# A change to a kernel

A Trainium2 kernel in raw Bass. Each change is traced through the code before it is run; then its result is given, and at the end why.

## The inputs

The reference program's inputs, by name, type and shape:

~~~text
x: float32 [32, 64, 128]
ctx_1024: float32 [32, 64, 128]
L0_xattn_w_q: float32 [128, 128]
L0_xattn_w_k: float32 [128, 128]
L0_xattn_w_v: float32 [128, 128]
L0_ffn_shared_w1: float32 [512, 128]
L0_ffn_shared_w2: float32 [128, 512]
L0_ffn_experts_w1: float32 [8, 512, 128]
L0_ffn_experts_w2: float32 [8, 128, 512]
L0_ffn_gate_w: float32 [8, 128]
~~~

## The kernel

This version passes the check below. Parts that the changes do not touch are left out, as marked.

~~~python
from contextlib import ExitStack
import concourse.bass as bass
from concourse import mybir
P = 128
F32 = mybir.dt.float32
I32 = mybir.dt.int32
U32 = mybir.dt.uint32
BF16 = mybir.dt.bfloat16
ALU = mybir.AluOpType
ACT = mybir.ActivationFunctionType
AX_X = mybir.AxisListType.X
EPS = 1e-5
MASKED = -1.0e35
TAKEN = -3.0e38
RSQRT_MAGIC = float(0x5F3759DF)
THIRDS = ((0, 3), (3, 6), (6, 8))
PARTS = ((0, 6), (6, 11), (11, 16))
SHARED = (0, 1, 3, 2)
ROW = 132
NOWHERE = 1 << 20
EARLY = 15
U = 3
def expert_blocks(tokens, experts):
    return 2 * tokens // P + experts - 1
def build(nc, acts, w_small, w1_cols, w2_cols, out_rows, routed, picked):
    QUADS, _, _, QW = acts.shape
    QT = QW // P
    TILES = QUADS * QT
    D = P
    T = TILES * P
    NE = w1_cols.shape[1] - 1
    HID = w1_cols.shape[2]
    HC = HID // P
    S = 64
    GT = 8
    GROUPS = TILES // GT
    QG = GT // QT
    SCALE = 1.0 / D ** 0.5
    REGION = T + P
    BLOCKS = expert_blocks(T, NE)
    CANDIDATES = (T // P) * NE
    assert CANDIDATES == P
    TURNS = BLOCKS // U
    assert BLOCKS == TURNS * U
    with ExitStack() as ctx:
        def sb(name, shape, dt=F32):
            return ctx.enter_context(nc.sbuf_tensor(name, shape, dt))
        def sem(name):
            return ctx.enter_context(nc.semaphore(name))
        acts_sb = sb("acts_sb", [P, QUADS, 3, QW])
        def x_cols_of(q):
            return acts_sb[:, q, 0, :]
        def x_tile(i):
            return acts_sb[:, i // QT, 1, (i % QT) * D:(i % QT + 1) * D]
        def c_cols(at, n):
            return acts_sb[:, at // QW, 2, at % QW:at % QW + n]
        W_EARLY, W_ALL = 2 * D, w_small.shape[1]
        EXT = D + NE + 1
# ... lines 59 to 63 left out
        w1_sb = sb("w1_sb", [P, NE + 1, HID])
        w2_sb = sb("w2_sb", [P, NE + 1, HC, D])
        ident = sb("ident", [P, P])
        ident_b = sb("ident_b", [P, P], BF16)
# ... lines 68 to 70 left out
        before = sb("before", [P, P], BF16)
        rank_key = sb("rank_key", [P, GT, NE])
        region_start = sb("region_start", [P, GT, NE])
        slot_no = sb("slot_no", [P, BLOCKS])
        lane = sb("lane", [P, 1], I32)
        expert_no = sb("expert_no", [P, NE])
# ... lines 77 to 88 left out
        slot = sb("slot", [P, 1])
        one_hot = sb("one_hot", [P, BLOCKS])
        empty_row = sb("empty_row", [P, ROW])
        wq_c = sb("wq_c", [P, D])
# ... lines 93 to 109 left out
        newton = sb("newton", [P, GT])
        x2 = sb("x2", [P, TILES, D])
        sent = sb("sent", [P, TILES, 2, ROW])
        x2nT = sb("x2nT", [P, T])
# ... lines 114 to 128 left out
        count_f = sb("count_f", [1, NE])
        block_expert = sb("block_expert", [1, BLOCKS], I32)
        block_row = sb("block_row", [1, BLOCKS], I32)
        tail_row = sb("tail_row", [1, NE], I32)
        rows_needed = sb("rows_needed", [1, BLOCKS], I32)
        holds = sb("holds", [1, 3, BLOCKS])
        last_slot = sb("last_slot", [1, 3])
        landed_f = sb("landed_f", [1, 3, U])
# ... lines 137 to 141 left out
        half_turn = sb("half_turn", [P, TILES])
        h_sb = sb("h_sb", [P, 2, HC, QW])
        acc = sb("acc", [P, TILES, D])
        xg = sb("xg", [P, U, ROW])
        xgT = sb("xgT", [P, U, P])
        w1_blk = sb("w1_blk", [P, U, HID])
        hT = sb("hT", [P, U, HID])
        y_sb = sb("y_sb", [P, BLOCKS, D])
        goes_to = sb("goes_to", [P, BLOCKS], U32)
        row_gate = sb("row_gate", [P, BLOCKS])
        def y_quad(k, q):
            return acts_sb[:, q, 2 * k, :].rearrange("p (i d) -> p i d", d=D)
        def ps(name, shape):
            return ctx.enter_context(nc.psum_tensor(name, shape, F32))
# ... lines 156 to 158 left out
        def o_tile(i, c0, c1):
            return wide_ps[:, i // 3, (i % 3) * EXT + c0:(i % 3) * EXT + c1]
        def o_part(j0, j1, n, c0, c1):
            return wide_ps[:, j0:j1, 0:n * EXT].rearrange("p j (i e) -> p j i e", e=EXT)[:, :, :, c0:c1]
# ... lines 163 to 169 left out
        RANKS = TILES * NE
        ps_count = wide_ps[:, 2, :]
        TABLES = 2 * P
        ld_w = sem("ld_w")
        ld_w2 = sem("ld_w2")
        ld_x = [sem(f"ld_x{i}") for i in range(QUADS)]
        ld_cT = [sem(f"ld_cT{i}") for i in range(QUADS)]
        ld_shared = sem("ld_shared")
        ld_experts = sem("ld_experts")
# ... lines 179 to 197 left out
        x2nT_psum = sem("x2nT_psum")
# ... lines 199 to 210 left out
        x2n_done = sem("x2n_done")
        x2nT_done = sem("x2nT_done")
        chosen_done = sem("chosen_done")
        rank_psum = sem("rank_psum")
# ... lines 215 to 230 left out
        h_psum = sem("h_psum")
        h_sbuf = sem("h_sbuf")
        y_psum = sem("y_psum")
        acc_done = sem("acc_done")
        ld_blk = [sem(f"ld_blk{u}") for u in range(U)]
        xg_psum = sem("xg_psum")
# ... lines 237 to 240 left out
        yb_psum = sem("yb_psum")
        yb_ready = sem("yb_ready")
        yb_sent = [sem(f"yb_sent{u}") for u in range(U)]
        ld_y = [[sem(f"ld_y{k}_{j}") for j in range(3)] for k in range(2)]
        high_added = sem("high_added")
        half_turn_done = sem("half_turn_done")
        stored = sem("stored")
        dve_step = sem("dve_step")
        pool_step = sem("pool_step")
        def all_turns(eng, body, peeled=1):
            for turn in range(peeled):
                for u in range(U):
                    body(turn * U + u, turn, u)
            with eng.Fori(peeled, TURNS - 1) as turn:
                for u in range(U):
                    body(turn * U + u, turn, u)
            for u in range(U):
                body((TURNS - 1) * U + u, TURNS - 1, u)
        BACK = ((0, 2), (2, 3), (3, 4))
        results = picked.rearrange("(k p i) d -> k p i d", k=2, i=TILES)
        def fill_tails(eng, k):
            half = slice(k * NE // 2, (k + 1) * NE // 2)
            eng.wait_ge(tails_known, 1)
            _, rows = nc.values_load_multi_w_load_instructions(tail_row[0:1, half], engines=[eng.engine], min_val=P,
                                                               max_val=P + NE * REGION - P)
            for r in rows:
                eng.dma_start(routed[bass.ds(r, P), :], empty_row[:]).then_inc(tails_done[k], 16)
        block = ctx.enter_context(nc.Block())
        @block.sync
        def _(sp):
            sp.dma_start(w_sb[:, 0:W_EARLY], w_small[:, 0:W_EARLY]).then_inc(ld_w, 16)
            for g in range(GROUPS):
                quads = range(g * QG, (g + 1) * QG)
                for q in quads:
                    sp.dma_start(acts_sb[:, q, 0:2, :], acts[q, :, 0:2, :]).then_inc(ld_x[q], 16)
                    if q == 0:
                        sp.dma_start(w_sb[:, W_EARLY:W_ALL], w_small[:, W_EARLY:W_ALL]).then_inc(ld_w2, 16)
                for q in quads:
                    sp.dma_start(acts_sb[:, q, 2, :], acts[q, :, 2, :]).then_inc(ld_cT[q], 16)
            sp.dma_start(w1_sb[:, NE, :], w1_cols[:, NE, :]).then_inc(ld_shared, 16)
            sp.dma_start(w2_sb[:, NE, :, :], w2_cols[:, NE, :, :]).then_inc(ld_shared, 16)
            sp.wait_ge(route_consts, 1)
            sp.dma_start(routed[0:P, :], empty_row[:]).then_inc(spare_done, 16)
            sp.dma_start(w1_sb[:, 0:NE, :], w1_cols[:, 0:NE, :]).then_inc(ld_experts, 16)
            sp.dma_start(w2_sb[:, 0:NE, :, :], w2_cols[:, 0:NE, :, :]).then_inc(ld_experts, 16)
            fill_tails(sp, 0)
            sp.wait_ge(blocks_known, 1)
            def look_up(b):
                r = sp.value_load(block_row[0:1, bass.ds(b, 1)], min_val=0, max_val=NE * REGION)
                if isinstance(b, int) and b < EARLY:
                    return r, sp.value_load(rows_needed[0:1, b:b + 1], min_val=1, max_val=len(PARTS))
                return r, None
            ahead = [look_up(b) for b in range(2)]
            sp.wait_ge(spare_done, 16)
            for k in range(2):
                sp.wait_ge(tails_done[k], 16 * (NE // 2))
            def load_block(b, turn, u):
                first = isinstance(turn, int) and turn == 0
                r, needed = ahead[b] if first and u < 2 else look_up(b)
                if needed is not None:
                    sp.wait_ge(rows_ready, needed)
                elif isinstance(b, int) and b == EARLY:
                    sp.wait_ge(rows_ready, len(PARTS))
                if not first:
                    sp.wait_ge(w1_ready, b - U + 1)
                sp.dma_start(xg[:, u, :], routed[bass.ds(r, P), :]).then_inc(ld_blk[u], 16)
            all_turns(sp, load_block, peeled=EARLY // U + 1)
            for j, (q0, q1) in enumerate(BACK):
                counts = [sp.value_load(landed[0:1, j * U + u:j * U + u + 1], min_val=16, max_val=16 * TURNS)
                          for u in range(U)]
                for u in range(U):
                    sp.wait_ge(yb_sent[u], counts[u])
                for k in range(2):
                    sp.dma_start(acts_sb[:, q0:q1, 2 * k, :],
                                 results[k, :, q0 * QT:q1 * QT, :].rearrange("p (q i) d -> p q (i d)", i=QT)
                                 ).then_inc(ld_y[k][j], 16)
            for n, (q0, q1) in ((2, (0, 2)), (3, (3, 4)), (4, (2, 3))):
                sp.wait_ge(high_added, n)
                sp.dma_start(out_rows[:, q0 * QT:q1 * QT, :], acc[:, q0 * QT:q1 * QT, :]).then_inc(stored, 16)
            sp.wait_ge(stored, 16 * 3)
            for u in range(U):
                sp.wait_ge(yb_sent[u], 16 * TURNS)
        @block.gpsimd
        def _(pool):
            steps = [0]
            def link(ins):
                steps[0] += 1
                ins.then_inc(pool_step, 1)
                pool.wait_ge(pool_step, steps[0])
            G = nc.gpsimd
# ... lines 331 to 350 left out
            link(G.iota(region_start[:], pattern=[[0, GT], [REGION, NE]], base=P, channel_multiplier=0,
                        allow_small_or_imprecise_dtypes=True))
            link(G.iota(slot_no[:], pattern=[[1, BLOCKS]], base=1, channel_multiplier=0,
                        allow_small_or_imprecise_dtypes=True))
            link(G.iota(lane[:], pattern=[[0, 1]], base=0, channel_multiplier=1))
# ... lines 356 to 367 left out
            def inverse_root(dst, var):
                n = var.shape[1]
                link(G.tensor_scalar(var_eps[:, 0:n], var, EPS, None, ALU.add))
                return G.tensor_tensor(dst, var_eps[:, 0:n], minus_half[:, 0:n], ALU.pow)
# ... lines 372 to 376 left out
            for q in range(QG):
                tiles = slice(q * QT, (q + 1) * QT)
                pool.wait_ge(var2_first, q + 1)
                link(inverse_root(rstd2[:, tiles], mv2[:, tiles, 1]))
# ... lines 381 to 383 left out
            def send(m, i, k):
                g = i // GT
                pool.wait_ge(placed, g + 1)
                if k:
                    pool.wait_ge(copied, g + 1)
                else:
                    pool.wait_ge(x2n_done, i + 1)
                G.indirect_dma_start(routed, bass.IndirectOffsetOnAxis(place[:, i, k:k + 1].bitcast(U32), 0),
                                     sent[:, i, k, :], None).then_inc(sent_part[m], 16)
            def mark_part(m):
                i0, i1 = PARTS[m]
                pool.wait_ge(sent_part[m], 32 * (i1 - i0))
                G.memset(mark_only[:], 0.0).then_inc(rows_ready, 1)
                pool.wait_ge(rows_ready, m + 1)
# ... lines 398 to 403 left out
            mark_part(len(PARTS) - 1)
            for b in range(BLOCKS):
                turn, u = divmod(b, U)
                pool.wait_ge(yb_ready, b + 1)
                if turn:
                    pool.wait_ge(yb_sent[u], 16 * turn)
# ... lines 410 to 412 left out
        def _(pe):
            mm = nc.tensor.matmul
            def keep_busy(n):
                for _ in range(n):
                    mm(ps_t[1][:, 0:P], ident[:], ident[:], start=True, stop=True)
# ... lines 418 to 421 left out
            def project_t(q):
                pe.wait_ge(ld_x[q], 16)
                if q == 0:
                    pe.wait_ge(qkw_done, 1)
                if q >= 2:
                    pe.wait_ge(t_sbuf, q - 1)
                mm(ps_t[q % 2][:], qk_w[:], x_cols_of(q), start=True, stop=True).then_inc(t_psum, 1)
            def project_v(g, j):
                i0, i1 = (g * GT + i for i in THIRDS[j])
                pe.wait_ge(ld_cT[(i1 - 1) // QT], 16)
                if g == 0 and j == 0:
                    pe.wait_ge(vg_done, 1)
# ... lines 434 to 439 left out
                    last = mm(ps_v[g * 3 + j][:, at:at + EXT - 1], c_cols(i * P, P), wv_ext, start=True, stop=True)
                last.then_inc(v_psum, 1)
            def weigh_gates():
                pe.wait_ge(consts_done, 1)
                pe.wait_ge(ld_w2, 16)
                pe.wait_ge(qkw_done, 1)
                mm(ps_small[:, D:D + NE], centre[:], gw_sb, start=True, stop=True).then_inc(gw_psum, 1)
            def weigh_values():
                pe.wait_ge(gw_done, 1)
                mm(ps_small[:, D + NE:D + 2 * NE], wvT_sb, gw_c[:], start=True, stop=True).then_inc(vg_psum, 1)
            def gate_x(q):
                pe.wait_ge(ld_x[q], 16)
                if q == 0:
                    pe.wait_ge(gw_done, 1)
                for i in range(q * QT, (q + 1) * QT):
                    last = mm(ps_route[:, i * NE:(i + 1) * NE], acts_sb[:, q, 0, (i % QT) * P:(i % QT + 1) * P],
                              gw_c[:], start=True, stop=True)
                last.then_inc(xg_known, 1)
            def score(g):
                pe.wait_ge(t_sbuf, QG * (g + 1))
                if g:
                    pe.wait_ge(qkw_done, 1)
                    pe.wait_ge(gw_done, 1)
                    pe.wait_ge(vg_done, 1)
                for q in range(QG * g, QG * (g + 1)):
                    pe.wait_ge(ld_cT[q], 16)
                mm(ps_s[g][:], ident_b[:], causal[:].unsqueeze(1).to_broadcast([P, GT, S]), start=True, stop=False)
                for i in range(GT):
                    for b in range(2):
                        at = (g * GT + i) * P + b * S
                        last = mm(ps_s[g][b * S:(b + 1) * S, i * S:(i + 1) * S], tT[:, at:at + S],
                                  c_cols(at, S), start=False, stop=(i == GT - 1))
                last.then_inc(s_psum, 1)
            def transpose_probs(g):
                pe.wait_ge(exp_done, g + 1)
                if g:
                    pe.wait_ge(pT_done, QG * g)
                else:
                    pe.wait_ge(t_sbuf, QUADS)
                for q in range(QG):
                    for i in range(QT):
                        last = nc.tensor.transpose(ps_pT[q][:, i * P:(i + 1) * P], probs[:, g, q * QT + i, :], ident[:])
                    last.then_inc(pT_psum, 1)
            def attend(g):
                if g:
                    pe.wait_ge(o_read, g)
                else:
                    pe.wait_ge(consts_done, 1)
                for j, (i0, i1) in enumerate(THIRDS):
                    pe.wait_ge(pT_done, QG * g + (i1 - 1) // QT + 1)
                    pe.wait_ge(v_sbuf, 3 * g + j + 1)
                    if g:
                        pe.wait_ge(x2_done, 3 * (g - 1) + j + 1)
                    for i in range(i0, i1):
                        last = mm(o_tile(i, 0, EXT), pT[:, i, :], v_sb[:, g * GT + i, :], start=True, stop=True)
                    last.then_inc(o_psum, 1)
            def transpose_x2n(g, q):
                if g:
                    pe.wait_ge(x2nT_done, QG * (g - 1) + q + 1)
                elif q == 0:
                    pe.wait_ge(pT_done, QUADS)
                for i in range(QT):
                    pe.wait_ge(x2n_done, g * GT + q * QT + i + 1)
                    last = nc.tensor.transpose(ps_x2nT[q][:, i * P:(i + 1) * P],
                                               sent[:, g * GT + q * QT + i, 0, 0:D], ident[:])
                last.then_inc(x2nT_psum, 1)
            def rank(g):
                pe.wait_ge(chosen_done, g + 1)
                if g:
                    pe.wait_ge(rank_read, g)
                at = RANKS
                mm(ps_route[:, at:at + GT * NE], before[:], chosen[:, g * GT:(g + 1) * GT, :], start=True, stop=False)
                for t in range((g + 1) * GT - 1):
                    i = max(t + 1 - g * GT, 0)
                    last = mm(ps_route[:, at + i * NE:at + GT * NE], ones_b[:],
                              chosen[:, t:t + 1, :].to_broadcast([P, GT - i, NE]), start=False,
                              stop=(t == (g + 1) * GT - 2))
                last.then_inc(rank_psum, 1)
            def count():
                pe.wait_ge(o_read, GROUPS)
                mm(ps_count[:, 0:TILES * NE], ones_b[:], chosen[:], start=True, stop=True).then_inc(count_psum, 1)
            def number_slots():
                pe.wait_ge(valid_known, 1)
                mm(ps_count[:, P:P + 1], before[:], valid_b[:], start=True, stop=True).then_inc(slot_psum, 1)
            def tabulate():
                pe.wait_ge(one_hot_known, 1)
                for j in range(6):
                    at = TABLES + j * BLOCKS
                    last = mm(ps_count[0:1, at:at + BLOCKS], cand[:, j:j + 1], one_hot[:], start=True, stop=True)
                last.then_inc(table_psum, 1)
            def up(n, c0, c1):
                q = SHARED[n]
                if n == 0 and c0 == 0:
                    pe.wait_ge(ld_shared, 32)
                    pe.wait_ge(v_sbuf, 3 * GROUPS)
                if c0 == 0:
                    pe.wait_ge(x2nT_done, q + 1)
                    if n == QUADS - 1:
                        pe.wait_ge(hT_done, BLOCKS)
                for c in range(c0, c1):
                    m = n * HC + c
                    if m >= 2:
                        pe.wait_ge(h_sbuf, m - 1)
                    mm(ps_up[m % 2][:], w1_sb[:, NE, c * P:(c + 1) * P], x2nT[:, q * QW:(q + 1) * QW],
                       start=True, stop=True).then_inc(h_psum, 1)
            def down(n, i0, i1):
                pe.wait_ge(h_sbuf, HC * (n + 1))
                if n == 2:
                    pe.wait_ge(acc_done, 1)
                elif n == 0:
                    pe.wait_ge(x2_done, 3 * GROUPS)
                    pe.wait_ge(o_read, GROUPS)
                for i in range(i0, i1):
                    for c in range(HC):
                        last = mm(ps_y[n][:, i * D:(i + 1) * D], h_sb[:, n % 2, c, i * P:(i + 1) * P],
                                  w2_sb[:, NE, c, :], start=(c == 0), stop=(c == HC - 1))
                if i1 == QT:
                    last.then_inc(y_psum, 1)
            def down_by_chunk(n):
                for c in range(HC):
                    pe.wait_ge(h_sbuf, HC * n + c + 1)
                    for i in range(QT):
                        last = mm(ps_y[n][:, i * D:(i + 1) * D], h_sb[:, n % 2, c, i * P:(i + 1) * P],
                                  w2_sb[:, NE, c, :], start=(c == 0 and i == 0), stop=(c == HC - 1 and i == QT - 1))
                last.then_inc(y_psum, 1)
            keep_busy(1)
            weigh_gates()
            project_t(0)
            gate_x(0)
            project_t(1)
            weigh_values()
            gate_x(1)
            score(0)
            project_t(2)
            project_t(3)
            project_v(0, 0)
            score(1)
            transpose_probs(0)
            project_v(0, 1)
            project_v(0, 2)
            attend(0)
            gate_x(2)
            gate_x(3)
            transpose_probs(1)
            for j in range(3):
                project_v(1, j)
            attend(1)
            rank(0)
            transpose_x2n(0, 0)
            up(0, 0, 2)
            transpose_x2n(0, 1)
            up(0, 2, HC)
            up(1, 0, HC)
            down(0, 0, 3)
            rank(1)
            count()
            down(0, 3, QT)
            transpose_x2n(1, 0)
            transpose_x2n(1, 1)
            down(1, 0, 1)
            number_slots()
            down(1, 1, 2)
            tabulate()
            down(1, 2, QT)
            up(2, 0, HC)
            down(2, 0, 2)
            def turn_rows(b, turn, u):
                pe.wait_ge(ld_blk[u], 16 * (turn + 1))
                if not (isinstance(b, int) and b == 0):
                    pe.wait_ge(xgT_done, b)
                nc.tensor.transpose(ps_xg[:, 0:P], xg[:, u, 0:D], ident[:]).then_inc(xg_psum, 1)
            def block_up(b, u):
                pe.wait_ge(w1_ready, b + 1)
                for c in range(HC):
                    last = mm(ps_hT[u][:, c * P:(c + 1) * P], w1_blk[:, u, c * P:(c + 1) * P], xgT[:, u, :],
                              start=True, stop=True)
                last.then_inc(hT_psum, 1)
            def block_down(b, turn, u):
                e = pe.value_load(block_expert[0:1, bass.ds(b, 1)], min_val=0, max_val=NE)
                pe.wait_ge(hT_done, b + 1)
                if isinstance(b, int) and b == 0:
                    pe.wait_ge(acc_done, QUADS - 1)
                if not (isinstance(turn, int) and turn == 0):
                    pe.wait_ge(yb_ready, b - U + 1)
                for c in range(HC):
                    last = mm(ps_yb[u][:, 0:D], hT[:, u, c * P:(c + 1) * P],
                              w2_sb[:, bass.ds(e, 1), c, :].rearrange("p a d -> p (a d)"),
                              start=(c == 0), stop=(c == HC - 1))
                last.then_inc(yb_psum, 1)
            turn_rows(0, 0, 0)
            turn_rows(1, 0, 1)
            down(2, 2, QT)
            pe.wait_ge(waits_known, 1)
            pe.wait_ge(ld_experts, 32)
            block_up(0, 0)
            def block(b, turn, u):
                last_turn = isinstance(b, int)
                if not last_turn or b + 2 < BLOCKS:
                    turn_rows(b + 2, turn + (u + 2) // U, (u + 2) % U)
                if not last_turn or b + 1 < BLOCKS:
                    block_up(b + 1, (u + 1) % U)
                block_down(b, turn, u)
            all_turns(pe, block)
            up(QUADS - 1, 0, HC)
            down_by_chunk(QUADS - 1)
        @block.scalar
        def _(act):
            A = nc.scalar.activation
            act.wait_ge(qkw_psum, 1)
            A(qk_w[:], ps_small[:, 0:D], ACT.Copy, scale=SCALE).then_inc(qkw_done, 1)
            def evacuate_t(q):
                act.wait_ge(t_psum, q + 1)
                A(tT[:, q * QW:(q + 1) * QW], ps_t[q % 2][:], ACT.Copy).then_inc(t_sbuf, 1)
            def evacuate_v(g, j):
                n, (i0, i1) = 3 * g + j, THIRDS[j]
                act.wait_ge(v_psum, n + 1)
                A(v_sb[:, g * GT + i0:g * GT + i1, 0:EXT - 1],
                  ps_v[n][:, 0:(i1 - i0) * (EXT - 1)].rearrange("p (i e) -> p i e", e=EXT - 1),
                  ACT.Copy).then_inc(v_sbuf, 1)
            def softmax_exp(g):
                act.wait_ge(s_ready, g + 1)
                if g == 0:
                    act.wait_ge(probs_clear, 1)
                for b in range(2):
                    rows = slice(b * S, (b + 1) * S)
                    last = A(probs[rows, g, :, b * S:(b + 1) * S], s_sb[rows, g, :, :], ACT.Exp)
                last.then_inc(exp_done, 1)
            def evacuate_pT(g):
                for q in range(QG):
                    act.wait_ge(pT_psum, QG * g + q + 1)
                    if g and q == 0:
                        act.wait_ge(o_psum, 3 * g)
                    A(pT[:, q * QT:(q + 1) * QT, :], ps_pT[q][:].rearrange("p (i q) -> p i q", i=QT),
                      ACT.Copy).then_inc(pT_done, 1)
            def normalise(g, q):
                act.wait_ge(norm2_known[g], 1 if g else q + 1)
                for i in range(g * GT + q * QT, g * GT + (q + 1) * QT):
                    A(sent[:, i, 0, 0:D], x2[:, i, :], ACT.Identity, bias=shift2[:, i:i + 1],
                      scale=rstd2[:, i:i + 1]).then_inc(x2n_done, 1)
            def evacuate_x2nT(g, q):
                n = QG * g + q
                act.wait_ge(x2nT_psum, n + 1)
                A(x2nT[:, n * QW:(n + 1) * QW], ps_x2nT[q][:], ACT.Copy).then_inc(x2nT_done, 1)
            def hidden(n, c0, c1):
                for c in range(c0, c1):
                    act.wait_ge(h_psum, HC * n + c + 1)
                    if n >= 2 and c == 0:
                        act.wait_ge(y_psum, n - 1)
                    A(h_sb[:, n % 2, c, :], ps_up[(n * HC + c) % 2][:], ACT.Silu).then_inc(h_sbuf, 1)
            act.wait_ge(gw_psum, 1)
            A(gw_c[:], ps_small[:, D:D + NE], ACT.Copy).then_inc(gw_done, 1)
            evacuate_t(0)
            evacuate_t(1)
            act.wait_ge(vg_psum, 1)
            A(wv_gw, ps_small[:, D + NE:D + 2 * NE], ACT.Copy).then_inc(vg_done, 1)
            evacuate_t(2)
            evacuate_t(3)
            act.wait_ge(consts_done, 1)
            softmax_exp(0)
            evacuate_v(0, 0)
            evacuate_pT(0)
            evacuate_v(0, 1)
            evacuate_v(0, 2)
            softmax_exp(1)
            evacuate_pT(1)
            for j in range(3):
                evacuate_v(1, j)
            def gate_turn(g):
                tiles = slice(g * GT, (g + 1) * GT)
                act.wait_ge(dm_done, g + 1)
                A(half_turn[:, tiles], dm[:, tiles], ACT.Tanh, scale=0.5).then_inc(half_turn_done, 1)
            act.wait_ge(route_consts, 1)
            normalise(0, 0)
            evacuate_x2nT(0, 0)
            A(table_loaded[:], ident[0:1, 0:1], ACT.Silu)
            gate_turn(0)
            normalise(0, 1)
            hidden(0, 0, 2)
            evacuate_x2nT(0, 1)
            hidden(0, 2, HC)
            hidden(1, 0, 2)
            normalise(1, 0)
            normalise(1, 1)
            hidden(1, 2, HC)
            gate_turn(1)
            evacuate_x2nT(1, 0)
            evacuate_x2nT(1, 1)
            fill_tails(act, 1)
            hidden(2, 0, HC)
            def block_hidden(b, turn, u):
                act.wait_ge(hT_psum, b + 1)
                A(hT[:, u, :], ps_hT[u][:], ACT.Silu).then_inc(hT_done, 1)
            all_turns(act, block_hidden)
            hidden(QUADS - 1, 0, HC)
        @block.vector
        def _(dve):
            steps = [0]
            def link(ins):
                steps[0] += 1
                ins.then_inc(dve_step, 1)
                dve.wait_ge(dve_step, steps[0])
            V = nc.vector
            def rsqrt(dst, var, y, v):
                link(V.tensor_scalar(v, var, EPS, None, ALU.add))
                link(V.tensor_scalar(dst.bitcast(I32), v.bitcast(I32), 1, None, ALU.logical_shift_right))
                link(V.tensor_scalar(dst.bitcast(I32), dst.bitcast(I32), -1.0, RSQRT_MAGIC, ALU.mult, ALU.add))
                for _ in range(3):
                    link(V.tensor_tensor(y, v, dst, ALU.mult))
                    link(V.scalar_tensor_tensor(y, y, -0.5, dst, ALU.mult, ALU.mult))
                    link(V.scalar_tensor_tensor(dst, y, 1.5, dst, ALU.add, ALU.mult))
            def statistics(src, mv, tiles):
                for i in tiles:
                    last = V.bn_stats(stat[:, i, :], src(i))
                link(last)
                for i in tiles:
                    last = V.bn_aggr(mv[:, i, :], stat[:, i, :])
                return last
            def statistics1(q):
                dve.wait_ge(ld_x[q], 16)
                last = statistics(x_tile, mv1, range(q * QT, (q + 1) * QT))
                if q % QG == QG - 1:
                    last.then_inc(var1_known, 1)
            def softmax(g):
                dve.wait_ge(s_psum, g + 1)
                scores = ps_s[g][:].rearrange("p (i s) -> p i s", s=S)
                link(V.reduce_max(s_max[:], scores, AX_X))
                V.tensor_tensor(s_sb[:, g, :, :], scores, s_max[:].unsqueeze(2).to_broadcast([P, GT, S]),
                                ALU.subtract).then_inc(s_read, 1)
                dve.wait_ge(s_read, g + 1)
                dve.wait_ge(norm1_known, g + 1)
                V.tensor_tensor(s_sb[:, g, :, :], s_sb[:, g, :, :],
                                rstd1[:, g * GT:(g + 1) * GT].unsqueeze(2).to_broadcast([P, GT, S]),
                                ALU.mult).then_inc(s_ready, 1)
            def residual(g):
                for j, (i0, i1) in enumerate(THIRDS):
                    dve.wait_ge(o_psum, 3 * g + j + 1)
                    link(V.reciprocal(rsum[:, i0:i1], o_part(j, j + 1, i1 - i0, EXT - 1, EXT)[:, 0, :, 0]))
                    for i in range(i0, i1):
                        last = V.scalar_tensor_tensor(x2[:, g * GT + i, :], o_tile(i, 0, D), rsum[:, i:i + 1],
                                                      x_tile(g * GT + i), ALU.mult, ALU.add)
                    last.then_inc(x2_done, 1)
            def statistics2(g):
                dve.wait_ge(x2_done, 3 * (g + 1))
                if g:
                    statistics(lambda i: x2[:, i, :], mv2, range(GT, TILES)).then_inc(var2_known, 1)
                    return
                for q in range(QG):
                    statistics(lambda i: x2[:, i, :], mv2, range(q * QT, (q + 1) * QT)).then_inc(var2_first, 1)
            def norm2(g):
                tiles = slice(g * GT, (g + 1) * GT)
                dve.wait_ge(var2_known, 1)
                rsqrt(rstd2[:, tiles], mv2[:, tiles, 1], newton[:], ve[:])
                V.scalar_tensor_tensor(shift2[:, tiles], mv2[:, tiles, 0], -1.0, rstd2[:, tiles], ALU.mult,
                                       ALU.mult).then_inc(norm2_known[g], 1)
            def logits_of(g):
                for j0, j1, n in ((0, 2, 3), (2, 3, 2)):
                    i0, i1 = j0 * 3, j0 * 3 + (j1 - j0) * n
                    last = V.tensor_tensor(
                        logits[:, i0:i1, :].rearrange("p (j i) e -> p j i e", i=n), o_part(j0, j1, n, D, D + NE),
                        rsum[:, i0:i1].rearrange("p (j i) -> p j i", i=n).unsqueeze(3).to_broadcast(
                            [P, j1 - j0, n, NE]), ALU.mult)
                last.then_inc(o_read, 1)
                dve.wait_ge(o_read, g + 1)
                dve.wait_ge(xg_known, QUADS)
                x_part = ps_route[:, g * GT * NE:(g + 1) * GT * NE].rearrange("p (i e) -> p i e", e=NE)
                link(V.tensor_tensor(logits[:], logits[:], x_part, ALU.add))
            def wide(a):
                return a.unsqueeze(2).to_broadcast([P, GT, NE])
            def mark(one_hot, values, top, key):
                link(V.tensor_tensor(tmp[:], values, wide(top), ALU.is_equal))
                link(V.tensor_tensor(tmp[:], tmp[:], rank_key[:], ALU.mult))
                link(V.reduce_max(key, tmp[:], AX_X))
                link(V.tensor_tensor(one_hot, tmp[:], wide(key), ALU.is_equal))
            def choose(g):
                tiles = slice(g * GT, (g + 1) * GT)
                link(V.reduce_max(m1[:], logits[:], AX_X))
                mark(first[:], logits[:], m1[:], key1[:])
                link(V.scalar_tensor_tensor(rest[:], first[:], TAKEN, logits[:], ALU.mult, ALU.add))
                link(V.reduce_max(m2[:], rest[:], AX_X))
                mark(second[:], rest[:], m2[:], key2[:])
                V.tensor_tensor(chosen[:, tiles, :], first[:], second[:], ALU.add).then_inc(chosen_done, 1)
                V.tensor_tensor(dm[:, tiles], m2[:], m1[:], ALU.subtract)
                link(V.tensor_tensor(best_is_low[:, tiles], key1[:], key2[:], ALU.is_gt))
            def gate_arguments(g):
                tiles = slice(g * GT, (g + 1) * GT)
                link(V.tensor_scalar(low_side[:], best_is_low[:, tiles], -2.0, 1.0, ALU.mult, ALU.add))
                link(V.tensor_tensor(dm[:, tiles], dm[:, tiles], low_side[:], ALU.mult))
                dve.wait_ge(norm2_known[g], 1 if g else QG)
                V.tensor_tensor(dm[:, tiles], dm[:, tiles], rstd2[:, tiles], ALU.mult).then_inc(dm_done, 1)
            def put_gates(g):
                tiles = slice(g * GT, (g + 1) * GT)
                dve.wait_ge(half_turn_done, g + 1)
                V.tensor_scalar(sent[:, tiles, 0, D + 1], half_turn[:, tiles], 0.5, 0.5, ALU.mult, ALU.add)
                V.tensor_scalar(sent[:, tiles, 1, D + 1], half_turn[:, tiles], -0.5, 0.5, ALU.mult,
                                ALU.add).then_inc(placed, 1)
            def assign(g):
                dve.wait_ge(rank_psum, g + 1)
                ranks = ps_route[:, RANKS:RANKS + GT * NE].rearrange("p (i e) -> p i e", e=NE)
                V.tensor_tensor(rest[:], ranks, region_start[:], ALU.add).then_inc(rank_read, 1)
                dve.wait_ge(rank_read, g + 1)
                tiles = slice(g * GT, (g + 1) * GT)
                link(V.tensor_tensor(tmp[:], chosen[:, tiles, :], rest[:], ALU.mult))
                V.reduce_max(place_high[:], tmp[:], AX_X)
                link(V.reduce_sum(place_sum[:], tmp[:], AX_X))
                V.tensor_copy(place[:, tiles, 1], place_high[:])
                V.tensor_tensor(place[:, tiles, 0], place_sum[:], place_high[:], ALU.subtract)
            def add_results(k, q, base=acc):
                dve.wait_ge(ld_y[k][max(q - 1, 0)], 16)
                tiles = slice(q * QT, (q + 1) * QT)
                return V.tensor_tensor(acc[:, tiles, :], base[:, tiles, :], y_quad(k, q), ALU.add)
            def copy_rows(g):
                tiles = slice(g * GT, (g + 1) * GT)
                dve.wait_ge(x2n_done, GT * (g + 1))
                V.tensor_copy(sent[:, tiles, 1, 0:D], sent[:, tiles, 0, 0:D]).then_inc(copied, 1)
            def know_candidates():
                dve.wait_ge(route_consts, 1)
                V.tensor_scalar(own_expert_i[:], lane[:], NE - 1, None, ALU.bitwise_and)
                link(V.tensor_scalar(own_start_i[:], lane[:], 3, 7, ALU.logical_shift_right, ALU.logical_shift_left))
                V.tensor_copy(own_start[:], own_start_i[:])
                link(V.tensor_copy(cand[:, 1:2], own_expert_i[:]))
                V.tensor_scalar(own_end[:], own_start[:], float(P), None, ALU.add)
                V.tensor_scalar(own_mask[:], expert_no[:], cand[:, 1:2], None, ALU.is_equal)
                link(V.tensor_scalar(slot[:], cand[:, 1:2], float(REGION), float(P), ALU.mult, ALU.add))
                V.tensor_tensor(cand[:, 0:1], slot[:], own_start[:], ALU.add).then_inc(own_known, 1)
            def plan_blocks():
                dve.wait_ge(count_psum, 1)
                dve.wait_ge(own_known, 1)
                counts = ps_count[:, 0:TILES * NE].rearrange("p (i e) -> p i e", e=NE)
                V.tensor_tensor(own[:], counts, own_mask[:].unsqueeze(1).to_broadcast([P, TILES, NE]), ALU.mult)
                link(V.reduce_sum(count_f[:], ps_count[0:1, 0:TILES * NE].rearrange("p (i e) -> p e i", e=NE), AX_X))
                V.tensor_tensor(tail_row[:], count_f[:], region_start[0:1, 0, :], ALU.add).then_inc(tails_known, 1)
                link(V.reduce_sum(per_tile[:], own[:], AX_X))
                link(V.tensor_tensor_scan(upto[:], ones16[:], per_tile[:], 0.0, ALU.mult, ALU.add))
                V.tensor_scalar(valid_b[:], upto[:, TILES - 1:TILES], own_start[:, 0:1], None, ALU.is_gt
                                ).then_inc(valid_known, 1)
                link(V.tensor_scalar(cand[:, 3:6], upto[:, 7:TILES:4], own_start[:, 0:1], None, ALU.is_gt))
                link(V.tensor_scalar(slot[:], upto[:, TILES - 1:TILES], own_end[:, 0:1], None, ALU.min))
                link(V.tensor_scalar(late[:], upto[:, 5:11:5], slot[:, 0:1], None, ALU.is_lt))
                link(V.reduce_sum(cand[:, 2:3], late[:], AX_X))
                dve.wait_ge(slot_psum, 1)
                link(V.tensor_scalar(slot[:], ps_count[:, P:P + 1], 1.0, cand[:, 5:6], ALU.add, ALU.mult))
                V.tensor_scalar(one_hot[:], slot_no[:], slot[:, 0:1], None, ALU.is_equal).then_inc(one_hot_known, 1)
            def read_tables():
                dve.wait_ge(table_psum, 1)
                def table(j):
                    return ps_count[0:1, TABLES + j * BLOCKS:TABLES + (j + 1) * BLOCKS]
                V.tensor_scalar(rows_needed[:], table(2), 1.0, None, ALU.add)
                V.tensor_copy(block_expert[:], table(1))
                V.tensor_copy(block_row[:], table(0)).then_inc(blocks_known, 1)
                slots = slot_no[0:1, :].unsqueeze(1).to_broadcast([1, 3, BLOCKS])
                flags = ps_count[0:1, TABLES + 3 * BLOCKS:TABLES + 6 * BLOCKS].rearrange("p (k b) -> p k b", b=BLOCKS)
                link(V.tensor_tensor(holds[:], flags, slots, ALU.mult))
                link(V.reduce_max(last_slot[:], holds[:], AX_X))
                link(V.tensor_tensor(holds[:], slots, last_slot[:].unsqueeze(2).to_broadcast([1, 3, BLOCKS]), ALU.is_le))
                link(V.reduce_sum(landed_f[:], holds[:].rearrange("p k (t u) -> p k u t", u=U), AX_X))
                V.tensor_scalar(landed[:], landed_f[:].rearrange("p k u -> p (k u)"), 16.0, 16.0, ALU.mult,
                                ALU.max).then_inc(waits_known, 1)
            def add_shared(n, base=x2):
                dve.wait_ge(y_psum, n + 1)
                q = SHARED[n]
                tiles = slice(q * QT, (q + 1) * QT)
                return V.tensor_tensor(acc[:, tiles, :], ps_y[n].rearrange("p (i d) -> p i d", i=QT),
                                       base[:, tiles, :], ALU.add)
            V.memset(probs[:], 0.0).then_inc(probs_clear, 1)
            dve.wait_ge(ld_w, 16)
            link(statistics(lambda i: wq_sb, mv1, range(1)))
            V.tensor_scalar(wq_c[:], wq_sb, mv1[:, 0, 0:1], None, ALU.subtract).then_inc(wq_centred, 1)
            dve.wait_ge(wq_centred, 1)
            statistics1(0)
            statistics1(1)
            know_candidates()
            statistics1(2)
            softmax(0)
            statistics1(3)
            softmax(1)
            residual(0)
            statistics2(0)
            logits_of(0)
            dve.wait_ge(route_consts, 1)
            choose(0)
            gate_arguments(0)
            assign(0)
            put_gates(0)
            residual(1)
            statistics2(1)
            norm2(1)
            copy_rows(0)
            logits_of(1)
            choose(1)
            gate_arguments(1)
            assign(1)
            put_gates(1)
            plan_blocks()
            read_tables()
            copy_rows(1)
            for n in range(QUADS - 2):
                add_shared(n).then_inc(acc_done, 1)
            dve.wait_ge(blocks_known, 1)
            dve.wait_ge(ld_experts, 32)
            def expert_of(b):
                return V.value_load(block_expert[0:1, bass.ds(b, 1)], min_val=0, max_val=NE)
            def stage(b, u, e):
                dve.wait_ge(xg_psum, b + 1)
                V.tensor_copy(xgT[:, u, :], ps_xg[:, 0:P]).then_inc(xgT_done, 1)
                V.tensor_copy(w1_blk[:, u, :], w1_sb[:, bass.ds(e, 1), :].rearrange("p a h -> p (a h)"))
                V.tensor_copy(row_gate[:, bass.ds(b, 1)], xg[:, u, D + 1:D + 2])
                V.tensor_copy(goes_to[:, bass.ds(b, 1)], xg[:, u, D:D + 1].bitcast(U32)).then_inc(w1_ready, 1)
            def result(b, turn, u):
                dve.wait_ge(yb_psum, b + 1)
                gate = row_gate[:, bass.ds(b, 1)]
                V.tensor_scalar(y_sb[:, bass.ds(b, 1), :].rearrange("p a d -> p (a d)"), ps_yb[u][:, 0:D], gate, None,
                                ALU.mult).then_inc(yb_ready, 1)
            stage(0, 0, expert_of(0))
            stage(1, 1, expert_of(1))
            add_shared(QUADS - 2).then_inc(acc_done, 1)
            def block(b, turn, u):
                more = not isinstance(b, int) or b + 2 < BLOCKS
                if more:
                    e = expert_of(b + 2)
                if not isinstance(b, int) or b > 0:
                    result(b - 1, turn if u else turn - 1, (u - 1) % U)
                if more:
                    stage(b + 2, (u + 2) % U, e)
            all_turns(dve, block)
            result(BLOCKS - 1, TURNS - 1, U - 1)
            dve.wait_ge(acc_done, QUADS - 1)
            dve.wait_ge(waits_known, 1)
            for q in range(2):
                link(add_results(0, q))
                add_results(1, q).then_inc(high_added, 1)
            link(add_results(0, 2, x2))
            link(add_results(1, 2))
            link(add_results(0, 3))
            add_results(1, 3).then_inc(high_added, 1)
            add_shared(QUADS - 1, acc).then_inc(high_added, 1)
def kernel(x, ctx_1024, L0_xattn_w_q, L0_xattn_w_k, L0_xattn_w_v, L0_ffn_shared_w1, L0_ffn_shared_w2,
           L0_ffn_experts_w1, L0_ffn_experts_w2, L0_ffn_gate_w):
    import numpy as np
    import concourse.bacc as bacc
    from concourse.bass_utils import run_bass_kernel_spmd
    B, S, D = x.shape
    tiles = B * S // P
    QW = 4 * P
    quads = B * S // QW
    HID = L0_ffn_shared_w1.shape[0]
    NE = L0_ffn_gate_w.shape[0]
    w1 = np.concatenate([np.asarray(L0_ffn_experts_w1), np.asarray(L0_ffn_shared_w1)[None]])
    w2 = np.concatenate([np.asarray(L0_ffn_experts_w2), np.asarray(L0_ffn_shared_w2)[None]])
    laid_out = {
        "acts": np.stack([np.asarray(x).reshape(quads, QW, D).transpose(0, 2, 1),
                          np.asarray(x).reshape(quads, QW // P, P, D).transpose(0, 2, 1, 3).reshape(quads, P, QW),
                          np.asarray(ctx_1024).reshape(quads, QW, D).transpose(0, 2, 1)], axis=2),
        "w_small": np.concatenate([np.asarray(L0_xattn_w_q).T, np.asarray(L0_xattn_w_k).T,
                                   np.asarray(L0_xattn_w_v).T, np.asarray(L0_ffn_gate_w).T,
                                   np.asarray(L0_xattn_w_v)], axis=1),
        "w1_cols": w1.transpose(2, 0, 1),
        "w2_cols": w2.transpose(2, 0, 1).reshape(HID // P, P, NE + 1, D).transpose(1, 2, 0, 3),
    }
    nc = bacc.Bacc("TRN2", target_bir_lowering=False, num_devices=1)
    arrays, args = {}, []
    for name, a in laid_out.items():
        arrays[name] = np.ascontiguousarray(a)
        args.append(nc.dram_tensor(name, a.shape, mybir.dt.from_np(a.dtype), kind="ExternalInput").ap())
    args.append(nc.dram_tensor("out_rows", (P, tiles, D), F32, kind="ExternalOutput").ap())
    args.append(nc.dram_tensor("routed", (NE * (B * S + P) + P, ROW), F32, kind="Internal").ap())
    args.append(nc.dram_tensor("picked", (2 * B * S, D), F32, kind="Internal").ap())
    build(nc, *args)
    r = run_bass_kernel_spmd(nc, [arrays], core_ids=[0])
    return np.ascontiguousarray(r.results[0]["out_rows"].transpose(1, 0, 2)).reshape(B, S, D)
~~~

## The check

Each version is built for the chip and then run in the instruction-level simulator with its race detector on. The run must end, and the outputs must be finite and agree with the reference within bounds. A version can fail by a data race, a semaphore race, a deadlock, NaN or inf, wrong values, a read of memory that it has not written, or a refusal by the build. The simulator fills memory that was never written with NaN and refuses most reads of bytes that still belong to an earlier tile.

## Change 1, to the kernel above

~~~diff
--- before.py
+++ after.py
@@ -534,7 +534,7 @@
                     pe.wait_ge(v_sbuf, 3 * GROUPS)
                 if c0 == 0:
                     pe.wait_ge(x2nT_done, q + 1)
-                    if n == QUADS - 1:
+                    if n == QUADS - 2:
                         pe.wait_ge(hT_done, BLOCKS)
                 for c in range(c0, c1):
                     m = n * HC + c
@@ -545,7 +545,7 @@
             def down(n, i0, i1):
                 pe.wait_ge(h_sbuf, HC * (n + 1))
                 if n == 2:
-                    pe.wait_ge(acc_done, 1)
+                    pe.wait_ge(yb_ready, BLOCKS)
                 elif n == 0:
                     pe.wait_ge(x2_done, 3 * GROUPS)
                     pe.wait_ge(o_read, GROUPS)
@@ -601,8 +601,6 @@
             down(1, 1, 2)
             tabulate()
             down(1, 2, QT)
-            up(2, 0, HC)
-            down(2, 0, 2)
             def turn_rows(b, turn, u):
                 pe.wait_ge(ld_blk[u], 16 * (turn + 1))
                 if not (isinstance(b, int) and b == 0):
@@ -618,7 +616,7 @@
                 e = pe.value_load(block_expert[0:1, bass.ds(b, 1)], min_val=0, max_val=NE)
                 pe.wait_ge(hT_done, b + 1)
                 if isinstance(b, int) and b == 0:
-                    pe.wait_ge(acc_done, QUADS - 1)
+                    pe.wait_ge(acc_done, QUADS - 2)
                 if not (isinstance(turn, int) and turn == 0):
                     pe.wait_ge(yb_ready, b - U + 1)
                 for c in range(HC):
@@ -626,9 +624,10 @@
                               w2_sb[:, bass.ds(e, 1), c, :].rearrange("p a d -> p (a d)"),
                               start=(c == 0), stop=(c == HC - 1))
                 last.then_inc(yb_psum, 1)
+            pe.wait_ge(x2nT_done, QUADS)
             turn_rows(0, 0, 0)
             turn_rows(1, 0, 1)
-            down(2, 2, QT)
+            pe.wait_ge(h_sbuf, HC * (QUADS - 2))
             pe.wait_ge(waits_known, 1)
             pe.wait_ge(ld_experts, 32)
             block_up(0, 0)
@@ -640,7 +639,10 @@
                     block_up(b + 1, (u + 1) % U)
                 block_down(b, turn, u)
             all_turns(pe, block)
-            up(QUADS - 1, 0, HC)
+            up(QUADS - 2, 0, HC)
+            up(QUADS - 1, 0, 2)
+            down(QUADS - 2, 0, QT)
+            up(QUADS - 1, 2, HC)
             down_by_chunk(QUADS - 1)
         @block.scalar
         def _(act):
@@ -725,11 +727,11 @@
             evacuate_x2nT(1, 0)
             evacuate_x2nT(1, 1)
             fill_tails(act, 1)
-            hidden(2, 0, HC)
             def block_hidden(b, turn, u):
                 act.wait_ge(hT_psum, b + 1)
                 A(hT[:, u, :], ps_hT[u][:], ACT.Silu).then_inc(hT_done, 1)
             all_turns(act, block_hidden)
+            hidden(QUADS - 2, 0, HC)
             hidden(QUADS - 1, 0, HC)
         @block.vector
         def _(dve):
@@ -951,7 +953,6 @@
                                 ALU.mult).then_inc(yb_ready, 1)
             stage(0, 0, expert_of(0))
             stage(1, 1, expert_of(1))
-            add_shared(QUADS - 2).then_inc(acc_done, 1)
             def block(b, turn, u):
                 more = not isinstance(b, int) or b + 2 < BLOCKS
                 if more:
@@ -962,15 +963,16 @@
                     stage(b + 2, (u + 2) % U, e)
             all_turns(dve, block)
             result(BLOCKS - 1, TURNS - 1, U - 1)
-            dve.wait_ge(acc_done, QUADS - 1)
+            dve.wait_ge(acc_done, QUADS - 2)
             dve.wait_ge(waits_known, 1)
             for q in range(2):
                 link(add_results(0, q))
                 add_results(1, q).then_inc(high_added, 1)
             link(add_results(0, 2, x2))
             link(add_results(1, 2))
-            link(add_results(0, 3))
-            add_results(1, 3).then_inc(high_added, 1)
+            link(add_results(0, 3, x2))
+            link(add_results(1, 3))
+            add_shared(QUADS - 2, acc).then_inc(high_added, 1)
             add_shared(QUADS - 1, acc).then_inc(high_added, 1)
 def kernel(x, ctx_1024, L0_xattn_w_q, L0_xattn_w_k, L0_xattn_w_v, L0_ffn_shared_w1, L0_ffn_shared_w2,
            L0_ffn_experts_w1, L0_ffn_experts_w2, L0_ffn_gate_w):
~~~

### Trace

1. Inventory, in diff order.
- `up`: the wait `hT_done >= BLOCKS` moves from n == 3 to n == 2 (banks `ps_up`).
- `down`: n == 2 waits `yb_ready >= BLOCKS` instead of `acc_done >= 1` (bank `ps_y[2]`).
- PE prologue: `up(2, 0, HC)` and `down(2, 0, 2)` leave.
- `block_down`, b == 0: `acc_done` threshold 3 becomes 2.
- PE before the blocks: new wait `x2nT_done >= 4`; `down(2, 2, QT)` becomes a wait `h_sbuf >= 2 * HC`.
- PE tail: `up(2)`, `up(3, 0, 2)`, `down(2)`, `up(3, 2, HC)`, `down_by_chunk(3)`.
- ACT: `hidden(2)` moves behind `block_hidden`.
- DVE: `add_shared(2)` with its `acc_done` leaves the prologue; the final wait drops to 2; quad 3 starts from `x2`, and `add_shared(2, acc)` now carries `high_added`.

2. Constants. `CANDIDATES == P` with 16 tiles gives NE = 8. BLOCKS = 2·2048/128 + 7 = 39, U = 3, TURNS = 13. QUADS = 4, QT = 4, QG = 2, SHARED = (0, 1, 3, 2). HC = HID // P = 512 / 128 = 4. The PSUM names `ps_y`, `ps_up`, `ps_hT`, `ps_yb`, `ps_xg` are bound in omitted lines, so aliasing has to be inferred from the waits.

3. Removed PE work and the waits that went with it. The old `up(2)` waited `x2nT_done >= SHARED[2] + 1 = 4`, and `down(2, 0, 2)` waited `h_sbuf >= 12`. Could `turn_rows(0)` now write a bank still being read by ACT? `pe.wait_ge(x2nT_done, QUADS)` stands before it, so all four x2nT evacuations are complete. `down(1, 0, 1)` earlier on PE waited `h_sbuf >= 8`, and only m = 0..7 of `ps_up` have been written by then. Both sources of older contents in the four upper banks are therefore drained. `block_up(0)` stands behind the same two facts plus the explicit `h_sbuf >= 8`.

4. `block_down(0)` with `acc_done >= 2`. The earlier value 3 covered the read of `ps_y[2]`, which has not been written at this point. `ps_y[0]` and `ps_y[1]` are read by `add_shared(n)` for n in range(2), giving exactly 2. The read of the count bank is covered by `pe.wait_ge(waits_known, 1)`. Nothing else in these banks is outstanding.

5. Does any waiter still need `acc_done` 3? The printed waiters are `block_down` (2), DVE's final wait (2), and formerly `down(2)`, now rewritten. The omitted lines of the Pool block cannot be checked. No printed wait is left unsatisfied.

6. PE tail, `up(2)`. At c0 == 0 it waits `x2nT_done >= 4` and `hT_done >= 39`. The last `hT_done` means ACT has read every `ps_hT`. PE's own `w1_ready >= 39` in `block_up(38)` stands after DVE's copy from `ps_xg`, since `w1_ready` is incremented by a later instruction of the FIFO DVE queue. So `ps_up` is free whichever of those banks it shares. m = 8 waits `h_sbuf >= 7`, m = 11 waits 10: each bank's occupant two chunks earlier has been read.

7. ACT side. After 39 `block_hidden` calls, `hidden(2)` waits `h_psum >= 9..12`, and at c == 0 `y_psum >= 1`, so `down(0)` has finished with `h_sb[:, 0]`. `hidden(3)` waits `y_psum >= 2`, met by `down(1)`, for `h_sb[:, 1]`. It does not overwrite the half which `down(2)` reads.

8. Could the interleaving deadlock? `up(3, 0, 2)`: m = 12 waits `h_sbuf >= 11`, m = 13 waits 12; both come from `hidden(2)`, which has all its input from `up(2)`. `down(2)` waits `h_sbuf >= 12` and `yb_ready >= 39`; the 39th is `result(38)` on DVE, which precedes DVE's waits on `ld_y` and `y_psum`. `up(3, 2, HC)` at m = 14 waits `h_sbuf >= 13`, coming from `hidden(3)` chunk 0, whose `y_psum >= 2` was met long before. No cycle forms. The split `up(3, 2, HC)` has c0 = 2 and skips the header waits, but `up(2)` and `up(3, 0, 2)` already made them.

9. `down(2)` into `ps_y[2]`. If this bank is one of the `ps_yb`, every reader has finished at `yb_ready >= 39`. If it shares with `ps_y[0]`, `acc_done >= 2` from `block_down(0)` covers that. Each tile's `start=(c == 0)` clears bits over the bank, as the Trainium skill's PSUM page states, but the previous tile's sum is complete by then and data is not cleared. `y_psum` reaches 3 at i1 == QT.

10. Can `down_by_chunk(3)` collide with DVE reading `ps_y[2]`? The same PSUM page says a TensorE write against a VectorE read in one bank and quadrant is an error. This would need `ps_y[3]` to sit in `ps_y[2]`'s bank. In the passing code, `down_by_chunk(3)` had no wait on the last results: PE knew only `yb_ready >= 36` from `block_down(38)`, while results 36 to 38 were still unordered with it. So `ps_y[3]` is outside the `ps_yb` banks. The earlier `acc_done >= 3` before the first block write points to `ps_y[2]` lying inside them. The two are then different banks, though the binding itself is in omitted lines. The other writers running at that time, `up(3, 2, HC)`, use `ps_up`, which the passing code ran under `hT_done` alone, so those are not `ps_yb` either.

11. DVE prologue without `add_shared(2)`. The lost `y_psum >= 3` wait: does a later stage depend on it? `stage(2)` writes slot 2 for the first time. `stage(3)` reuses slot 0 after `result(0)` in block(1), which waits `yb_psum >= 1`; that `block_down(0)` followed `block_up(0)` on PE, whose matmuls complete in program order per the Trainium skill's TensorE page. The reuse is ordered without the lost wait.

12. Final sums. Quads 0 and 1: base `acc` from `add_shared(0)`, `add_shared(1)`, covered by `acc_done >= 2`; `high_added` reaches 2. Quad 2: `x2` + y0, linked, + y1, linked. Quad 3: `add_results(0, 3, x2)` linked, `add_results(1, 3)` linked, then `add_shared(2, acc)` with q = SHARED[2] = 3, giving 3. Then `add_shared(3, acc)`, q = 2, giving 4. Quad 3's `acc` is no longer pre-written, and the new base `x2` is written by `residual` and never overwritten. Each quad receives x2, the shared result and both expert results once.

13. Stores. SP expects 2 → quads 0–1, 3 → quad 3, 4 → quad 2, matching step 12. `ld_y[k][max(q - 1, 0)]` gives entry 2 for quad 3, which BACK's (3, 4) fills. Writes to quad 2 do not touch the bytes of the quad 3 store.

14. Weighing. No fault follows from the printed lines. The riskiest new access is `down(2)` writing a result bank after the loop; `pe.wait_ge(yb_ready, BLOCKS)` closes it. The remaining uncertainty is the omitted bank bindings in step 10. The forecast is that the version passes.

Verdict before the run: it passes the check (chance of passing: 88 in 100).

### Result

The version passed the check. It also gave the right result on a Trainium2 chip.

## Why change 1 passed

A near version failed with a data race:

~~~text
PsumBankConflict: PSUM bank conflict (core 0): PE WRITE(bank0) and the earlier Activation READ(bank0) both use PSUM bank 0, partitions 0-31, and nothing orders them: the earlier instruction is Activation instruction #51 and engine PE is only synchronized with Activation instructions through #50.
Prior Instruction I-2137 : ACT Activation wait:S[x2nT_psum]>=3 out=[dt.float32@x2nT_set+1024:[[2048, 128], [1, 512]]] in=[dt.float32@bank0_set:[[512, 128], [1, 512]], 0, 1, 0] func=ActivationFunctionType.Copy  update:S[x2nT_done]++1
[cut]
~~~

From that version to this one:

~~~diff
--- before.py
+++ after.py
@@ -625,4 +625,5 @@
                               start=(c == 0), stop=(c == HC - 1))
                 last.then_inc(yb_psum, 1)
+            pe.wait_ge(x2nT_done, QUADS)
             turn_rows(0, 0, 0)
             turn_rows(1, 0, 1)
~~~

The weak place is PE's start of the expert blocks. In the kernel before the change `up(2, 0, HC)` stood there and waited `x2nT_done >= SHARED[2] + 1 = 4`, so all four x2nT evacuations had been read out before `turn_rows` ran. The change moves `up(2)` to the tail, and `pe.wait_ge(x2nT_done, QUADS)` keeps that ordering.

The near version differs only by lacking that line. Its prior access, `wait:S[x2nT_psum]>=3`, is `evacuate_x2nT(1, 0)`: n = 2, output at 2·512 = 1024. The message does not name the PE write. It comes after the missing line and before `block_down(0)`, whose `hT_done >= 1` is a later ACT instruction: a transpose into `ps_xg` by `turn_rows` or a matmul into `ps_hT` by `block_up`. The left-out bank bindings would tell which.

PE's earlier waits do not reach this read. `transpose_x2n(1, q)` waits on `x2nT_done` only for 1 and 2, and its `x2n_done` waits come from `normalise`, ahead of the read on ACT. `h_sbuf >= 8` comes from `hidden(1, 2, HC)`, ahead of it on ACT. `number_slots()` reaches, through DVE's `half_turn_done`, likely `gate_turn(1)`, the #50 of the message. `fill_tails(act, 1)` is issued after the evacuation, but issue is not completion.

The rule comes from the message and the PSUM skill page: a TensorE write and a ScalarE read of one bank and quadrant must be ordered. The chip run gave the right result.

The trace in hindsight. The forecast was right. Step 3 decided it: it asked whether `turn_rows(0)` could write a bank ACT still reads, and closed it with `pe.wait_ge(x2nT_done, QUADS)`, the very line the near version lacks. Its "the four upper banks" is false: the x2nT evacuation in the message reads bank 0. The other counts hold: 39 blocks, `h_sbuf` thresholds 7, 10, 11, 12 and 13, `yb_ready >= 36`, `high_added` 2, 3, 4. Step 10's separation of `ps_y[3]` from `ps_y[2]` and step 9's sharing cases rested on left-out bindings; the pass shows no bank conflict there. Step 5's doubt about unseen Pool waiters is settled: the run ended.

To carry over. When a block of matmuls is moved later on the PE queue, list the waits it carried and check that the reads they covered, those that moved with the block apart, are still ordered ahead of the next PE write into the same PSUM bank. A wait on an earlier instruction of the reading engine does not cover a later read on it.
